# A change to a kernel

A Trainium2 kernel in raw Bass. Each change is traced through the code before it is run; then its result is given, and at the end why.

## The inputs

From the reference program:

~~~python
kernel_name = 'mk_hybrid_d1_jaxref_r8_7beba3'
~~~

The reference program's inputs, by name, type and shape:

~~~text
L0_attn_a_x: float32 [1, 2048, 128]
L0_attn_a_w_qkv: float32 [128, 3072]
L0_attn_a_w_gates: float32 [128, 16]
L0_attn_a_w_out: float32 [1024, 128]
L0_attn_b_wq_w: float32 [128, 128]
L0_attn_b_wq_b: float32 [128]
L0_attn_b_wk_w: float32 [128, 128]
L0_attn_b_wk_b: float32 [128]
L0_attn_b_wv_w: float32 [128, 128]
L0_attn_b_wv_b: float32 [128]
L0_attn_b_wo_w: float32 [128, 128]
L0_attn_b_wo_b: float32 [128]
L0_ffn_Wg_s: float32 [256, 128]
L0_ffn_Wu_s: float32 [256, 128]
L0_ffn_Wd_s: float32 [128, 256]
L0_ffn_Wg: float32 [8, 256, 128]
L0_ffn_Wu: float32 [8, 256, 128]
L0_ffn_Wd: float32 [8, 128, 256]
L0_ffn_Wr: float32 [8, 128]
L0_ffn_rb: float32 [8]
~~~

## The kernel

This version passes the check below. Parts that the changes do not touch are left out, as marked.

~~~python
from contextlib import ExitStack
import concourse.bass as bass
from concourse import mybir
F32 = mybir.dt.float32
F32R = mybir.dt.float32r
ACT = mybir.ActivationFunctionType
ALU = mybir.AluOpType
AX = mybir.AxisListType
P = 128
T = 2048
BLK = 512
NB = T // BLK
NT = T // P
EPS = 1e-5
H = 16
DH = 64
PAIRS = H // 2
SOFTCAP = 50.0
KT_PER_BLK = BLK // P
def spread(full, diagonal):
    n, out = len(full) + len(diagonal), []
    ends = [-(-(i + 1) * n // len(diagonal)) - 1 for i in range(len(diagonal))]
    full, diagonal = iter(full), iter(diagonal)
    for i in range(n):
        out.append(next(diagonal) if i in ends else next(full))
    return out
def steps_of_a_pair():
    full = lambda qb: [(qb, j) for j in range(KT_PER_BLK * qb)]
    diagonal = lambda qb: [(qb, KT_PER_BLK * qb + i) for i in range(KT_PER_BLK)]
    steps = []
    for qb in range(1, NB - 1):
        steps += spread(full(qb), diagonal(qb))
    a, b = diagonal(NB - 1), diagonal(0)
    return steps + spread(full(NB - 1), [a[0], b[0], a[1], a[2], b[1], a[3]]) + b[2:]
STEPS = steps_of_a_pair()
NS = len(STEPS)
PLACE = {qb: (qb - 1) % NB for qb in range(NB)}
DIAG = [j >= KT_PER_BLK * qb for qb, j in STEPS]
# ... lines 39 to 45 stand in the diff
class Semaphores:
    def __init__(self, nc, ctx):
        self.nc, self.ctx, self.of = nc, ctx, {}
    def __call__(self, part, name):
        if (part, name) not in self.of:
            self.of[part, name] = self.ctx.enter_context(self.nc.semaphore(f"{part}_{name}"))
        return self.of[part, name]
    def clear(self, *parts):
        with self.nc.Block() as block:
            @block.gpsimd
            def _(pool):
                for (part, _), semaphore in self.of.items():
                    if part in parts:
                        pool.sem_clear(semaphore)
def wait(eng, semaphore, value):
    if not isinstance(value, int) or value > 0:
        eng.wait_ge(semaphore, value)
def layer_norm(nc, sems, x, xn, x_hi, x_lo, name, parts=True):
    Q = P // NB
    with ExitStack() as ctx:
        sb = lambda n, s, d=F32: ctx.enter_context(nc.sbuf_tensor(f"{name}_{n}", s, d))
        sem = lambda n: sems("ln", n)
        mean_of = sb("mean_of", [P, P])
        pick = sb("pick", [P, NB, P])
        eps = sb("eps", [P, 1])
        centred = sb("centred", [P, T])
        squared = sb("squared", [P, T])
        std = sb("std", [P, BLK])
        rstd = sb("rstd", [P, BLK])
        mean = ctx.enter_context(nc.psum_tensor(f"{name}_mean", [P, NB, BLK], F32))
        var = ctx.enter_context(nc.psum_tensor(f"{name}_var", [P, BLK], F32))
        spread = ctx.enter_context(nc.psum_tensor(f"{name}_spread", [P, NB - 1, BLK], F32))
        const_ready, zero_ready, mean_ready, centred_ready = sem("const_ready"), sem("zero_ready"), sem("mean_ready"), sem("centred_ready")
        squared_ready, var_ready, std_ready = sem("squared_ready"), sem("var_ready"), sem("std_ready")
        rstd_ready, spread_ready, xn_ready, hi_ready = sem("rstd_ready"), sem("spread_ready"), sem("xn_ready"), sem("hi_ready")
        block = ctx.enter_context(nc.Block())
        @block.gpsimd
        def _(pool):
            nc.gpsimd.memset(mean_of[:], 1.0 / P).then_inc(const_ready, 1)
            nc.gpsimd.memset(eps[:], EPS).then_inc(const_ready, 1)
            nc.gpsimd.memset(pick[:], 0.0).then_inc(zero_ready, 1)
            pool.wait_ge(zero_ready, 1)
            for b in range(NB):
                nc.gpsimd.memset(pick[b * Q:b * Q + 1, b], 1.0).then_inc(const_ready, 1)
        @block.tensor
        def _(pe):
            pe.wait_ge(const_ready, 2)
            for b in range(NB):
                nc.tensor.matmul(mean[:, b], mean_of[:], x[:, blk(b)], start=True, stop=True).then_inc(mean_ready, 1)
            pe.wait_ge(squared_ready, NB)
            for b in range(NB):
                nc.tensor.matmul(var[b * Q:(b + 1) * Q], mean_of[:, 0:Q], squared[:, blk(b)], start=True, stop=True).then_inc(var_ready, 1)
            pe.wait_ge(const_ready, 2 + NB)
            pe.wait_ge(rstd_ready, 1)
            for b in range(NB):
                if b == NB - 1:
                    pe.wait_ge(xn_ready, 1)
                nc.tensor.matmul(spread[:, b % (NB - 1)], pick[:, b], rstd[:], start=True, stop=True).then_inc(spread_ready, 1)
        @block.scalar
        def _(act):
            act.wait_ge(const_ready, 2)
            for b in range(NB):
                act.wait_ge(centred_ready, b + 1)
                nc.scalar.activation(squared[:, blk(b)], centred[:, blk(b)], ACT.Square).then_inc(squared_ready, 1)
            act.wait_ge(var_ready, NB)
            nc.scalar.activation(std[:], var[:], ACT.Sqrt, bias=eps[:, 0:1]).then_inc(std_ready, 1)
            for b in range(NB if parts else 0):
                act.wait_ge(xn_ready, b + 1)
                nc.scalar.copy(x_hi[:, blk(b)], xn[:, blk(b)]).then_inc(hi_ready, 1)
        @block.vector
        def _(dve):
            for b in range(NB):
                dve.wait_ge(mean_ready, b + 1)
                nc.vector.tensor_tensor(centred[:, blk(b)], x[:, blk(b)], mean[:, b], ALU.subtract).then_inc(centred_ready, 1)
            dve.wait_ge(std_ready, 1)
            nc.vector.reciprocal(rstd[:], std[:]).then_inc(rstd_ready, 1)
            for b in range(NB):
                dve.wait_ge(spread_ready, b + 1)
                nc.vector.tensor_tensor(xn[:, blk(b)], centred[:, blk(b)], spread[:, b % (NB - 1)], ALU.mult).then_inc(xn_ready, 1)
                if b > 0 and parts:
                    dve.wait_ge(hi_ready, b)
                    nc.vector.tensor_tensor(x_lo[:, blk(b - 1)], xn[:, blk(b - 1)], x_hi[:, blk(b - 1)].bitcast(F32), ALU.subtract)
            if parts:
                dve.wait_ge(hi_ready, NB)
                nc.vector.tensor_tensor(x_lo[:, blk(NB - 1)], xn[:, blk(NB - 1)], x_hi[:, blk(NB - 1)].bitcast(F32), ALU.subtract)
def values_and_gates(nc, sems, xn, x_hi, x_lo, w_qkv, w_gates, v_dram, gate_dram):
    VD = H * DH
    HALF = VD // 2
    RV = 4
    NPS = 6
    with ExitStack() as ctx:
        sb = lambda n, s, d=F32: ctx.enter_context(nc.sbuf_tensor(f"vg_{n}", s, d))
        sem = lambda n: sems("vg", n)
        wv = sb("wv", [P, VD])
        wv_hi = sb("wv_hi", [P, VD], F32R)
        wv_lo = sb("wv_lo", [P, VD], F32R)
        wg = sb("wg", [P, H])
        v_tile = sb("v_tile", [P, RV, VD])
        gate = sb("gate", [H, T])
        v_ps = ctx.enter_context(nc.psum_tensor("vg_v_ps", [P, NPS, BLK], F32))
        g_ps = ctx.enter_context(nc.psum_tensor("vg_g_ps", [H, 2, BLK], F32))
        w_loaded, wg_loaded, hi_ready, split_ready = sem("w_loaded"), sem("wg_loaded"), sem("hi_ready"), sem("split_ready")
        v_computed, v_copied_act, v_copied_dve = sem("v_computed"), sem("v_copied_act"), sem("v_copied_dve")
        g_computed, g_ready, stored = sem("g_computed"), sem("g_ready"), sem("stored")
        v_stored = [sem(f"v_stored{i}") for i in range(RV)]
        block = ctx.enter_context(nc.Block())
        @block.sync
        def _(sp):
            sp.dma_start(wv[:], w_qkv[:, 2 * VD:3 * VD]).then_inc(w_loaded, 16)
            sp.dma_start(wg[:], w_gates).then_inc(wg_loaded, 16)
            for t in range(NT):
                sp.wait_ge(v_copied_act, t + 1)
                sp.wait_ge(v_copied_dve, t + 1)
                sp.dma_start(v_dram[:, :, t, :].rearrange("a p d -> p a d"),
                             v_tile[:, t % RV].rearrange("p (a d) -> p a d", a=PAIRS)).then_inc(v_stored[t % RV], 16)
            sp.wait_ge(g_ready, NB)
            sp.dma_start(gate_dram.rearrange("a h t -> (a h) t"), gate[:]).then_inc(stored, 16)
            for stored_of in v_stored:
                sp.wait_ge(stored_of, 16 * NT // RV)
            sp.wait_ge(stored, 16)
        @block.tensor
        def _(pe):
            pe.wait_ge(split_ready, 1)
            for t in range(NT):
                for half in range(2):
                    n = 2 * t + half
                    if n >= NPS:
                        pe.wait_ge(v_copied_act if half == 0 else v_copied_dve, (n - NPS) // 2 + 1)
                    out, cols = v_ps[:, n % NPS], blk(half, HALF)
                    nc.tensor.matmul(out, x_hi[:, blk(t, P)], wv_hi[:, cols], start=True, stop=False)
                    nc.tensor.matmul(out, x_hi[:, blk(t, P)], wv_lo[:, cols], start=False, stop=False)
                    nc.tensor.matmul(out, x_lo[:, blk(t, P)], wv_hi[:, cols], start=False, stop=True).then_inc(v_computed, 1)
            pe.wait_ge(wg_loaded, 16)
            for b in range(NB):
                if b >= 2:
                    pe.wait_ge(g_ready, b - 1)
                nc.tensor.matmul(g_ps[:, b % 2], wg[:], xn[:, blk(b)], start=True, stop=True).then_inc(g_computed, 1)
        @block.scalar
        def _(act):
            for t in range(NT):
                act.wait_ge(v_computed, 2 * t + 1)
                if t >= RV:
                    act.wait_ge(v_stored[t % RV], 16 * (t // RV))
                nc.scalar.copy(v_tile[:, t % RV, 0:HALF], v_ps[:, (2 * t) % NPS]).then_inc(v_copied_act, 1)
            for b in range(NB):
                act.wait_ge(g_computed, b + 1)
                nc.scalar.activation(gate[:, blk(b)], g_ps[:, b % 2], ACT.Sigmoid).then_inc(g_ready, 1)
        @block.vector
        def _(dve):
            dve.wait_ge(w_loaded, 16)
            nc.vector.tensor_copy(wv_hi[:], wv[:]).then_inc(hi_ready, 1)
            dve.wait_ge(hi_ready, 1)
            nc.vector.tensor_tensor(wv_lo[:], wv[:], wv_hi[:].bitcast(F32), ALU.subtract).then_inc(split_ready, 1)
            for t in range(NT):
                dve.wait_ge(v_computed, 2 * t + 2)
                if t >= RV:
# ... lines 202 to 214 stand in the diff
        sem = lambda n: sems("at", n)
        w_y = sb("w_y", [P, P])
        w_raw = sb("w_raw", [P, WQK])
        w_hi = sb("w_hi", [P, WQK], F32R)
        w_lo = sb("w_lo", [P, WQK], F32R)
        q_hi = [[sb(f"q_hi{a}{h}", [P, T], F32R) for h in range(2)] for a in range(2)]
        q_lo = [[sb(f"q_lo{a}{h}", [P, T], F32R) for h in range(2)] for a in range(2)]
        k_hl = [[sb(f"k_hl{a}{h}", [P, T], F32R) for h in range(2)] for a in range(2)]
        v = [sb(f"v{a}", [P, NT, P]) for a in range(2)]
        capped = sb("capped", [P, 2, 2, BLK])
        probs = sb("probs", [P, RING, 2, BLK])
        psums = [sb(f"psums{a}", [P, 2, BLK]) for a in range(2)]
        ones = sb("ones", [P, 32])
        causal = sb("causal", [P, 2, P])
        den_row = sb("den_row", [2 * 32, 2, BLK])
        out_t = [sb(f"out_t{a}", [P, T]) for a in range(2)]
        factor_b = sb("factor_b", [P, T])
        den_r = sb("den_r", [P, 2 * T // P])
        gate_r = sb("gate_r", [P, 2 * T // P])
        rden = sb("rden", [P, 2 * T // P])
        factor = sb("factor", [P, 2 * T // P])
        scores = psum("scores", [P, 2, 2, BLK])
        o_ps = psum("o_ps", [P, 2, BLK])
        proj_ps = psum("proj_ps", [P, BLK])
        den_ps = psum("den_ps", [2 * 32, BLK])
# ... lines 240 to 246 stand in the diff
        den_stored = [sem(f"den_stored{i}") for i in range(2)]
        den_loaded, rden_ready, factor_ready = sem("den_loaded"), sem("rden_ready"), sem("factor_ready")
        factor_stored, factor_loaded, normed, y_computed = sem("factor_stored"), sem("factor_loaded"), sem("normed"), sem("y_computed")
        w_y_loaded, y_added = sem("w_y_loaded"), sem("y_added")
        block = ctx.enter_context(nc.Block())
        def run_pairs(eng, pair):
            pair(0, 0, False)
            pair(1, 1, False)
            with eng.Fori(1, PAIRS // 2 - 1) as i:
                pair(i * 2, 0, False)
# ... lines 257 to 262 stand in the diff
            for qb in sorted(range(NB), key=lambda qb: PLACE[qb]):
                if LAST[qb] + lag == n and not (isinstance(p, int) and p == PAIRS):
                    yield p, a, qb
                if LAST[qb] + lag - NS == n and not is_first(p):
                    yield p - 1, 1 - a, qb
        def queries(n):
            qb, j = STEPS[n]
            first = max(qb * BLK, j * P)
            return first, (qb + 1) * BLK - first, first - qb * BLK
        @block.sync
# ... lines 273 to 282 stand in the diff
                for stored in den_stored:
                    sp.wait_ge(stored, p * (16 * NB // 2))
                shape = dict(c=2 * T // P)
                sp.dma_start(den_r[:], den_dram[bass.ds(before, 1), 1:3].rearrange("a h (p c) -> (a h p) c", **shape)).then_inc(den_loaded, 16)
                sp.dma_start(gate_r[:], gate_dram[bass.ds(before, 1)].rearrange("a h (p c) -> (a h p) c", **shape)).then_inc(den_loaded, 16)
                wait(sp, y_computed, (p - 1) * NB)
                sp.dma_start(w_y[:], w_out[bass.ds(before * P, P)]).then_inc(w_y_loaded, 16)
                sp.wait_ge(factor_ready, p)
                sp.dma_start(factor_dram.rearrange("h (p c) -> (h p) c", **shape), factor[:]).then_inc(factor_stored, 16)
                sp.wait_ge(factor_stored, p * 16)
                for h in range(2):
                    sp.dma_start(factor_b[h * DH:(h + 1) * DH, :], factor_dram[h:h + 1].broadcast_to([DH, T])).then_inc(factor_loaded, 16)
            def store_denominators(p, qb):
                sp.wait_ge(den_copied, p * NB + PLACE[qb] + 1)
                buffer = PLACE[qb] % 2
                sp.dma_start(den_dram[bass.ds(p, 1), 1:3, blk(qb)].rearrange("a h t -> (a h) t"),
                             den_row[0:33:32, buffer]).then_inc(den_stored[buffer], 16)
            def pair(p, a, last):
                before = p - 1
                if not last:
                    sp.wait_ge(w_split, p + 1)
                    load_weights(p + 1)
                    wait(sp, pv_done, p * NS)
                    sp.wait_ge(v_loaded, p * 16 + 16)
                    load_values(p + 1, 1 - a)
# ... lines 308 to 317 stand in the diff
            sp.wait_ge(factor_stored, 16 * PAIRS)
            for stored in den_stored:
                sp.wait_ge(stored, 16 * NB // 2 * PAIRS)
        @block.tensor
        def _(pe):
            def scores_of(g, a, n):
                first, width, _ = queries(n)
                wait(pe, tanh_done, g - 1)
                for h in range(2):
                    keys = k_hl[a][h][:, blk(STEPS[n][1], P)]
                    out = scores[:, n % 2, h, 0:width]
                    nc.tensor.matmul(out, keys, q_hi[a][h][:, first:first + width], start=True, stop=False)
                    last = nc.tensor.matmul(out, keys, q_lo[a][h][:, first:first + width], start=False, stop=True)
                last.then_inc(scores_ready, 1)
            def outputs_of(p, g, a, n):
                qb, j = STEPS[n]
                _, width, at = queries(n)
                if DIAG[n]:
                    pe.wait_ge(masked, p * ND + sum(DIAG[:n]) + 1)
                else:
                    pe.wait_ge(exp_done, g + 1)
                bank = PLACE[qb] % 2
                if j == 0:
                    wait(pe, out_copied, p * NB + PLACE[qb] - 1)
                for h in range(2):
                    last = nc.tensor.matmul(o_ps[h * DH:(h + 1) * DH, bank, at:BLK], v[a][:, j, h * DH:(h + 1) * DH],
                                            probs[:, n % RING, h, 0:width], start=(j == 0), stop=(n == LAST[qb]),
                                            skip_group_check=True)
                last.then_inc(pv_done, 1)
            def project(u, out):
                w, b = u // NB, u % NB
                cols, xs = blk(w, P), blk(b)
                nc.tensor.matmul(out, w_hi[:, cols], x_hi[:, xs], start=True, stop=False)
                nc.tensor.matmul(out, w_hi[:, cols], x_lo[:, xs], start=False, stop=False)
                nc.tensor.matmul(out, w_lo[:, cols], x_hi[:, xs], start=False, stop=True).then_inc(proj_computed, 1)
            def denominators(p, a, qb):
                pe.wait_ge(summed, p * NS + LAST[qb] + 1)
                wait(pe, den_copied, p * NB + PLACE[qb])
                for h in range(2):
                    last = nc.tensor.matmul(den_ps[h * 32:(h + 1) * 32], ones[:], psums[PLACE[qb] % 2][:, h], start=True, stop=True)
                last.then_inc(den_computed, 1)
            def output_projection(p, b, last):
                if not last:
                    pe.wait_ge(proj_ready, (p + 1) * UNITS + sum(at < n_of_y[b] for at in PROJ_AT))
                wait(pe, y_added, (p - 1) * NB + b)
                if b == 0:
                    pe.wait_ge(w_y_loaded, p * 16)
                pe.wait_ge(normed, (p - 1) * NB + b + 1)
                nc.tensor.matmul(proj_ps[:], w_y[:], factor_b[:, blk(b)], start=True, stop=True).then_inc(y_computed, 1)
            n_of_y = {b: n for n, b in Y_AT.items()}
            def pair(p, a, last):
                for n in range(NS):
                    g = p * NS + n
                    if n + 2 < NS:
                        scores_of(g + 2, a, n + 2)
# ... lines 373 to 378 stand in the diff
                        if n == min(PROJ_AT):
                            pe.wait_ge(w_split, p + 2)
                        wait(pe, proj_ready, (p + 1) * UNITS + PROJ_AT[n])
                        wait(pe, y_added, (p - 1) * NB + sum(at < n for at in Y_AT))
                        project(PROJ_AT[n], proj_ps[:])
                    if n in Y_AT and not is_first(p):
                        output_projection(p, Y_AT[n], last)
                    for block_done in due(p, a, n, DEN_LAG):
                        denominators(*block_done)
                    if n > 0:
                        outputs_of(p, g - 1, a, n - 1)
                    elif not is_first(p):
                        outputs_of(p - 1, g - 1, 1 - a, NS - 1)
            pe.wait_ge(init_ready, 2)
            pe.wait_ge(w_split, 1)
            for u in range(UNITS):
# ... lines 395 to 400 stand in the diff
            run_pairs(pe, pair)
            outputs_of(PAIRS - 1, PAIRS * NS - 1, 1, NS - 1)
            for n in range(NS):
                for block_done in due(PAIRS, 0, n, DEN_LAG):
                    denominators(*block_done)
            for b in range(NB):
                output_projection(PAIRS, b, True)
        @block.scalar
        def _(act):
            def tanh(g, n):
                width = queries(n)[1]
                act.wait_ge(scores_ready, g + 1)
                wait(act, exp_done, g - 1)
                nc.scalar.activation(capped[:, n % 2, :, 0:width], scores[:, n % 2, :, 0:width], ACT.Tanh,
                                     scale=DH ** -0.5 / SOFTCAP).then_inc(tanh_done, 1)
            def exp(g, n):
                width = queries(n)[1]
                act.wait_ge(tanh_done, g + 1)
                wait(act, pv_done, g + 1 - RING)
                wait(act, summed, g + 1 - RING)
                nc.scalar.activation(probs[:, n % RING, :, 0:width], capped[:, n % 2, :, 0:width], ACT.Exp,
                                     scale=SOFTCAP).then_inc(exp_done, 1)
            def pair(p, a, last):
                for n in range(NS):
                    g = p * NS + n
                    if not (last and n == NS - 1):
                        tanh(g + 1, (n + 1) % NS)
                    exp(g, n)
# ... lines 429 to 435 stand in the diff
                                 scale=DH ** -0.5 / SOFTCAP).then_inc(tanh_done, 1)
            run_pairs(act, pair)
        @block.gpsimd
        def _(pool):
            def mask(p, g, n):
                pool.wait_ge(exp_done, g + 1)
                tile = probs[:, n % RING, :, 0:P]
                nc.gpsimd.tensor_tensor(tile, tile, causal[:], ALU.mult).then_inc(masked, 1)
            def normalise(p, a, b):
                if b == 0:
                    pool.wait_ge(factor_loaded, p * 32)
                    pool.wait_ge(out_copied, p * NB)
                part = factor_b[:, blk(b)]
                nc.gpsimd.tensor_tensor(part, out_t[1 - a][:, blk(b)], part, ALU.mult).then_inc(normed, 1)
            def pair(p, a, last):
                for n in range(NS):
                    if DIAG[n]:
                        mask(p, p * NS + n, n)
                    if n in NORM_AT and not is_first(p):
                        normalise(p, a, NORM_AT[n])
            nc.gpsimd.memset(ones[:], 1.0).then_inc(init_ready, 1)
            nc.gpsimd.memset(causal[:], 1.0).then_inc(init_ready, 1)
            pool.wait_ge(init_ready, 2)
            nc.gpsimd.affine_select(out=causal[:], in_=causal[:], pattern=[[0, 2], [1, P]], compare_op=ALU.is_ge, fill=0.0,
                                    base=0, channel_multiplier=-1).then_inc(init_ready, 1)
            pool.wait_ge(init_ready, 3)
            run_pairs(pool, pair)
            for b in range(NB):
                normalise(PAIRS, 0, b)
        @block.vector
        def _(dve):
            def sum_probs(p, g, n):
                qb, j = STEPS[n]
                _, width, at = queries(n)
                if DIAG[n]:
                    dve.wait_ge(masked, p * ND + sum(DIAG[:n]) + 1)
                else:
                    dve.wait_ge(exp_done, g + 1)
                new, total = probs[:, n % RING, :, 0:width], psums[PLACE[qb] % 2][:, :, at:BLK]
                if j == 0:
                    wait(dve, den_computed, p * NB + PLACE[qb] - 1)
                    nc.vector.tensor_copy(total, new).then_inc(summed, 1)
                else:
                    dve.wait_ge(summed, g)
                    nc.vector.tensor_tensor(total, total, new, ALU.add).then_inc(summed, 1)
            def split_weights(p):
                dve.wait_ge(w_loaded, p * (16 * NW) + 16 * NW)
                wait(dve, proj_computed, p * UNITS)
                nc.vector.tensor_copy(w_hi[:], w_raw[:]).then_inc(w_hi_ready, 1)
                dve.wait_ge(w_hi_ready, p + 1)
# ... lines 486 to 502 stand in the diff
                    wait(dve, normed, (p - 1) * NB)
                nc.vector.tensor_copy(out_t[a][:, blk(qb)], o_ps[:, PLACE[qb] % 2]).then_inc(out_copied, 1)
            def copy_denominators(p, a, qb):
                place = PLACE[qb]
                dve.wait_ge(den_computed, p * NB + place + 1)
                wait(dve, den_stored[place % 2], (p * (NB // 2) + place // 2) * 16)
                nc.vector.tensor_copy(den_row[:, place % 2], den_ps[:]).then_inc(den_copied, 1)
            def add_outputs(p, b):
                dve.wait_ge(y_computed, (p - 1) * NB + b + 1)
                nc.vector.tensor_tensor(x[:, blk(b)], x[:, blk(b)], proj_ps[:], ALU.add).then_inc(y_added, 1)
            def factors(p):
                dve.wait_ge(den_loaded, p * 32)
                nc.vector.reciprocal(rden[:], den_r[:]).then_inc(rden_ready, 1)
                dve.wait_ge(rden_ready, p)
                wait(dve, factor_stored, (p - 1) * 16)
                nc.vector.tensor_tensor(factor[:], rden[:], gate_r[:], ALU.mult).then_inc(factor_ready, 1)
            def pair(p, a, last):
                for n in range(NS):
                    sum_probs(p, p * NS + n, n)
                    if not last:
                        if n == SPLIT_AT:
                            split_weights(p + 1)
                        if n in PROJ_AT:
                            if n == min(PROJ_AT):
                                wait(dve, scores_ready, p * NS)
                            split_projection((p + 1) * UNITS + PROJ_AT[n], 1 - a, PROJ_AT[n], proj_ps[:])
                    if n == FACTOR_AT and not is_first(p):
                        factors(p)
                    if n in Y_AT and not is_first(p):
                        add_outputs(p, Y_AT[n])
                    finish(p, a, n)
            def finish(p, a, n):
                for block_done in due(p, a, n, OUT_LAG):
                    copy_outputs(*block_done)
                for block_done in due(p, a, n, DEN_COPY_LAG):
                    copy_denominators(*block_done)
            split_weights(0)
            for u in range(UNITS):
                split_projection(u, 0, u, scores[:, u // 2 % 2, u % 2], by_act=True)
            run_pairs(dve, pair)
            for n in range(NS):
                finish(PAIRS, 0, n)
            factors(PAIRS)
            for b in range(NB):
                add_outputs(PAIRS, b)
ROUTED = 8
EXPERTS = 1 + ROUTED
TOP_K = 2
HID = 256
CHUNKS = HID // P
UPB = EXPERTS * CHUNKS
RH = 6
RG = 3
LEAD = 3
def load_experts(nc, sems, wg_t, wu_t, wd_t, wgu_hi, wgu_lo, wd_hi, wd_lo):
    R = 3
    with ExitStack() as ctx:
        sem = lambda n: sems("le", n)
        wgu = ctx.enter_context(nc.sbuf_tensor("le_wgu", [P, R, 2, HID], F32))
        wd = ctx.enter_context(nc.sbuf_tensor("le_wd", [P, R, CHUNKS, P], F32))
        loaded = [sem(f"loaded{i}") for i in range(R)]
        hi_ready, split = sem("hi_ready"), sem("split")
        block = ctx.enter_context(nc.Block())
        @block.sync
        def _(sp):
            for e in range(EXPERTS):
                if e >= R:
                    sp.wait_ge(split, 2 * (e - R + 1))
                r = e % R
                sp.dma_start(wgu[:, r, 0], wg_t[e]).then_inc(loaded[r], 16)
                sp.dma_start(wgu[:, r, 1], wu_t[e]).then_inc(loaded[r], 16)
                sp.dma_start(wd[:, r], wd_t[e].rearrange("(c i) h -> i c h", c=CHUNKS)).then_inc(loaded[r], 16)
        @block.vector
        def _(dve):
            for e in range(EXPERTS):
                r = e % R
# ... lines 579 to 582 left out
                nc.vector.tensor_tensor(wgu_lo[:, e], wgu[:, r], wgu_hi[:, e].bitcast(F32), ALU.subtract).then_inc(split, 1)
                dve.wait_ge(hi_ready, 2 * e + 2)
                nc.vector.tensor_tensor(wd_lo[:, e], wd[:, r], wd_hi[:, e].bitcast(F32), ALU.subtract).then_inc(split, 1)
def route(nc, sems, xn, wr_t, rb, cw_dram, name):
    with ExitStack() as ctx:
        sb = lambda n, s, d=F32: ctx.enter_context(nc.sbuf_tensor(f"{name}_{n}", s, d))
        sem = lambda n: sems("rt", n)
# ... lines 590 to 594 left out
        before = sb("before", [P, E, E])
# ... lines 596 to 604 left out
        loaded, const_ready, before_ready, ident_ready = sem("loaded"), sem("const_ready"), sem("before_ready"), sem("ident_ready")
        logits_computed, logits_ready, probs_ready = sem("logits_computed"), sem("logits_ready"), sem("probs_ready")
        compared, step, cw_ready, cw_turned, cw_copied, stored = sem("compared"), sem("step"), sem("cw_ready"), sem("cw_turned"), sem("cw_copied"), sem("stored")
# ... lines 608 to 627 left out
        def _(pe):
            pe.wait_ge(loaded, 32)
            for t in range(NT):
                mm = nc.tensor.matmul(logits_ps[:, t], xn[:, blk(t, P)], wr[:], start=True, stop=True)
# ... lines 632 to 660 left out
def experts(nc, sems, x, x_hi, x_lo, wgu_hi, wgu_lo, wd_hi, wd_lo, cw_dram, name):
    with ExitStack() as ctx:
        sb = lambda n, s, d=F32: ctx.enter_context(nc.sbuf_tensor(f"{name}_{n}", s, d))
        sem = lambda n: sems("ex", n)
# ... lines 665 to 673 left out
        cw_loaded = [sem(f"cw_loaded{e}") for e in range(EXPERTS)]
        gate_ready, up_ready, silu_ready, hid_ready = sem("gate_ready"), sem("up_ready"), sem("silu_ready"), sem("hid_ready")
        hi_ready, lo_ready, down_ready, scaled, added = sem("hi_ready"), sem("lo_ready"), sem("down_ready"), sem("scaled"), sem("added")
# ... lines 677 to 683 left out
        def _(sp):
            def load(b, e):
                sp.dma_start(cw[:, e], cw_dram[e:e + 1, bass.ds(b * BLK, BLK)].broadcast_to([P, BLK])).then_inc(cw_loaded[e], 16)
# ... lines 687 to 693 left out
        def _(pe):
            def gate_up(b, i):
                e, c = i // CHUNKS, i % CHUNKS
                wait(pe, hid_ready, b * UPB + i - RG + 1)
                xs_hi, xs_lo = x_hi[:, bass.ds(b * BLK, BLK)], x_lo[:, bass.ds(b * BLK, BLK)]
                for which, out, ready in ((0, gate_ps, gate_ready), (1, up_ps, up_ready)):
                    out = out[:, i % RG]
                    hi, lo = wgu_hi[:, e, which, blk(c, P)], wgu_lo[:, e, which, blk(c, P)]
                    nc.tensor.matmul(out, hi, xs_hi, start=True, stop=False)
                    nc.tensor.matmul(out, hi, xs_lo, start=False, stop=False)
                    nc.tensor.matmul(out, lo, xs_hi, start=False, stop=True).then_inc(ready, 1)
            def down(b, e):
                wait(pe, scaled, b * EXPERTS + e)
                for c in range(CHUNKS):
                    i = e * CHUNKS + c
                    hi, lo = wd_hi[:, e, c], wd_lo[:, e, c]
                    wait(pe, hi_ready, b * UPB + i + 1)
                    nc.tensor.matmul(down_ps[:, 0], hi, hid_hi[:, i % RH], start=(c == 0), stop=False)
                    nc.tensor.matmul(down_ps[:, 0], lo, hid_hi[:, i % RH], start=False, stop=False)
                    wait(pe, lo_ready, b * UPB + i + 1)
                    mm = nc.tensor.matmul(down_ps[:, 0], hi, hid_lo[:, i % RH], start=False, stop=(c == CHUNKS - 1))
                mm.then_inc(down_ready, 1)
            def body(b, first, last):
                for i in range(UPB):
                    if i + LEAD < UPB:
                        gate_up(b, i + LEAD)
                    elif not last:
# ... lines 721 to 727 left out
        def _(act):
# ... lines 729 to 732 left out
            def body(b, first, last):
                for i in range(UPB):
                    if i + 1 < UPB:
                        silu_of(b, i + 1)
                    elif not last:
# ... lines 738 to 740 left out
                    nc.scalar.copy(hid_hi[:, i % RH], hid[:, i % RG]).then_inc(hi_ready, 1)
# ... lines 742 to 744 left out
        def _(dve):
# ... lines 746 to 756 left out
            def body(b, first, last):
                for i in range(UPB):
                    if i + 1 < UPB:
                        hidden(b, i + 1)
                    elif not last:
# ... lines 762 to 764 left out
                    nc.vector.tensor_tensor(hid_lo[:, i % RH], hid[:, i % RG], hid_hi[:, i % RH].bitcast(F32), ALU.subtract).then_inc(lo_ready, 1)
# ... lines 766 to 769 left out
                if last:
# ... lines 771 to 774 left out
        def _(pool):
            for b in range(NB):
                for e in range(EXPERTS):
                    xs = x[:, blk(b)]
# ... lines 779 to 781 left out
HB = 16
# ... lines 783 to 787 left out
def linear_attention(nc, sems, x, xn, wq_t, wk_t, wv_t, wo_t, bq, bq_groups, bk, bk_groups, bv, bo):
    with ExitStack() as ctx:
        sb_in = lambda c, n, s, d=F32: c.enter_context(nc.sbuf_tensor(f"la_{n}", s, d))
        sb = lambda n, s, d=F32: sb_in(ctx, n, s, d)
        psum = lambda c, n, s: c.enter_context(nc.psum_tensor(f"la_{n}", s, F32))
        sem = lambda n: sems("la", n)
# ... lines 794 to 804 left out
        const_ready, rep_loaded, w_loaded, w_rep_ready = sem("const_ready"), sem("rep_loaded"), sem("w_loaded"), sem("w_rep_ready")
        wo_loaded, own_lo_ready, own_ready, own_st_ready = sem("wo_loaded"), sem("own_lo_ready"), sem("own_ready"), sem("own_st_ready")
        qk_computed, qk_hi_ready, lo_ready, kv_computed, kv_ready = sem("qk_computed"), sem("qk_hi_ready"), sem("lo_ready"), sem("kv_computed"), sem("kv_ready")
        units = [(b, kind, g) for b in range(NB) for kind, g in [("q_t", 0)] + [(kind, g) for g in range(GROUPS) for kind in "qk"]]
        NU = len(units)
        lo_steps = [sum({"q_t": 0, "q": 1, "k": 2}[kind] for _, kind, _ in units[:n + 1]) for n in range(NU)]
        BANKS = 6
        with ExitStack() as c:
# ... lines 813 to 831 left out
            def _(sp):
                for i, src in enumerate((wq_t, wk_t, wv_t)):
                    sp.dma_start(w_nat[:, i], src).then_inc(w_loaded, 16)
                sp.dma_start(bq_c[:], bq.unsqueeze(1)).then_inc(rep_loaded, 16)
                for i, src in enumerate((bq_groups, bk_groups)):
                    for r in range(STACK):
                        sp.dma_start(bias_rep[r * PAD:(r + 1) * PAD, i], src).then_inc(rep_loaded, 16)
                for i, src in enumerate((bk, bv)):
                    sp.dma_start(bkv_r[:, i], src.unsqueeze(0).broadcast_to([P, P])).then_inc(rep_loaded, 16)
# ... lines 841 to 846 left out
            def _(pe):
                pe.wait_ge(w_loaded, 16 * 3)
                for n, (b, kind, g) in enumerate(units):
# ... lines 850 to 855 left out
                    nc.tensor.matmul(qk_ps[:, n % BANKS], w, xn[:, blk(b)], start=True, stop=True).then_inc(qk_computed, 1)
                for t in range(NT):
                    if t >= 2:
                        pe.wait_ge(kv_ready, t - 1)
                    nc.tensor.matmul(kv_ps[:, t % 2, 0:2 * P], xn[:, blk(t, P)], w_nat[:, 1:3].rearrange("p w d -> p (w d)"),
                                     start=True, stop=True).then_inc(kv_computed, 1)
            @block.scalar
            def _(act):
                act.wait_ge(rep_loaded, 16 * (4 + 2 * STACK))
                for n, (b, kind, g) in enumerate(units):
                    act.wait_ge(qk_computed, n + 1)
                    if kind == "q_t":
                        out, bias = q_t[:, blk(b)], bq_c[:, 0:1]
                    else:
                        out, bias = (q_st if kind == "q" else k_st)[:, g, blk(b)], bias_rep[:, "qk".index(kind), g:g + 1]
                    nc.scalar.activation(out, qk_ps[:, n % BANKS], ACT.Identity, bias=bias).then_inc(qk_hi_ready, 1)
            @block.vector
            def _(dve):
                dve.wait_ge(w_loaded, 16 * 3)
# ... lines 875 to 880 left out
                for n, (b, kind, g) in enumerate(units):
# ... lines 882 to 884 left out
                    rows = [slice(2 * PAD, P)] if kind == "q" else [slice(PAD, 2 * PAD), slice(3 * PAD, P)]
                    for r in rows:
                        part = (q_st if kind == "q" else k_st)[r, g, blk(b)]
                        nc.vector.scalar_tensor_tensor(out=part, in0=qk_ps[r, n % BANKS], scalar=bias_rep[r, "qk".index(kind), g:g + 1],
                                                       in1=part.bitcast(F32), op0=ALU.add, op1=ALU.subtract).then_inc(lo_ready, 1)
# ... lines 890 to 893 left out
        scores_ready, scores_copied, q_x_ready, masked_ready = sem("scores_ready"), sem("scores_copied"), sem("q_x_ready"), sem("masked_ready")
        sums_ready, state_ready, out_ready, out_copied, y_ready, y_added = sem("sums_ready"), sem("state_ready"), sem("out_ready"), sem("out_copied"), sem("y_ready"), sem("y_added")
        state_zeroed = sem("state_zeroed")
        PER_Y = BLK // P
        with ExitStack() as c:
# ... lines 899 to 901 left out
            scores = psum(c, "scores", [P, HB, P])
# ... lines 903 to 907 left out
            def _(pe):
                def scores_of(t):
                    pe.wait_ge(q_x_ready, t + 1)
                    for g in range(GROUPS):
                        if t > 0:
                            pe.wait_ge(scores_copied, (t - 1) * SB + g + 1)
                        nc.tensor.matmul(scores[:, g * PER_G:(g + 1) * PER_G], k_st[:, g, blk(t, P)], q_x[:, t % 2, g],
                                         start=True, stop=True).then_inc(scores_ready, 1)
                def outputs_of(t):
# ... lines 917 to 920 left out
                    for g in range(GROUPS):
                        nc.tensor.matmul(out_ps[:, t % 2, g], state[:, t % 2, g * PER_G:(g + 1) * PER_G].rearrange("p h d -> p (h d)"),
                                         q_t[:, blk(t, P)], start=(g == 0), stop=False, skip_group_check=True)
# ... lines 924 to 951 left out
            def _(act):
                for t in range(NT):
                    for g in range(GROUPS):
# ... lines 955 to 957 left out
                        heads = slice(g * PER_G, (g + 1) * PER_G)
                        nc.scalar.copy(masked[:, t % 2, heads], scores[:, heads]).then_inc(scores_copied, 1)
# ... lines 960 to 968 left out
            def _(dve):
                def spread(t):
# ... lines 971 to 973 left out
                    nc.vector.tensor_tensor(q_x[:, t % 2], q_st[:, :, blk(t, P)].bitcast(F32).unsqueeze(2).broadcast_to(shape),
                                            own_st[:].unsqueeze(1).unsqueeze(3).broadcast_to(shape), ALU.mult).then_inc(q_x_ready, 1)
                def add(b):
                    dve.wait_ge(y_ready, b + 1)
                    nc.vector.scalar_tensor_tensor(out=x[:, blk(b)], in0=y_ps[:], scalar=bo_c[:, 0:1], in1=x[:, blk(b)],
# ... lines 979 to 982 left out
                for t in range(NT):
# ... lines 984 to 995 left out
                    nc.vector.tensor_copy(out_t[b % 2][:, :, blk(t % PER_Y, P)], out_ps[:, t % 2]).then_inc(out_copied, 1)
# ... lines 997 to 999 left out
def program(nc, x_t, w_qkv, w_gates, w_out, wq_t, bq, wk_t, bk, wv_t, bv, wo_t, bo, bq_groups, bk_groups, wg_t, wu_t, wd_t, wr_t, rb, out_t):
# ... lines 1001 to 1006 left out
    with ExitStack() as ctx:
# ... lines 1008 to 1017 left out
        with ExitStack() as c:
            x_hi, x_lo = parts_in(c, "a")
            with nc.sbuf_tensor("xn_a", [P, T], F32) as xn:
                layer_norm(nc, sems, x, xn, x_hi, x_lo, "ln_a")
                values_and_gates(nc, sems, xn, x_hi, x_lo, w_qkv, w_gates, v_dram, gate_dram)
            softcap_attention(nc, sems, x, x_hi, x_lo, w_qkv, w_out, v_dram, gate_dram, den_dram, factor_dram)
# ... lines 1024 to 1045 left out
def kernel(**inputs):
# ... lines 1047 to 1051 left out
    both = lambda n: turn(np.concatenate([a[f"ffn_{n}_s"][None], a[f"ffn_{n}"]]))
    arrays = {"x_t": turn(a["attn_a_x"][0]), "w_qkv": a["attn_a_w_qkv"], "w_gates": a["attn_a_w_gates"], "w_out": a["attn_a_w_out"]}
# ... lines 1054 to 1066 left out
~~~

## The check

Each version is built for the chip and then run in the instruction-level simulator with its race detector on. The run must end, and the outputs must be finite and agree with the reference within bounds. A version can fail by a data race, a semaphore race, a deadlock, NaN or inf, wrong values, a read of memory that it has not written, or a refusal by the build. The simulator fills memory that was never written with NaN and refuses most reads of bytes that still belong to an earlier tile.

## Change 1, to the kernel above

~~~diff
--- before.py
+++ after.py
@@ -39,7 +39,7 @@
 ND = sum(DIAG)
 LAST = [max(n for n in range(NS) if STEPS[n][0] == qb) for qb in range(NB)]
 assert sorted(range(NB), key=lambda qb: LAST[qb]) == sorted(range(NB), key=lambda qb: PLACE[qb])
-UNITS = 4 * NB
+UNITS = 2 * NB
 RING = 4
 def blk(b, n=BLK):
     return slice(b * n, (b + 1) * n)
@@ -202,13 +202,13 @@
                     dve.wait_ge(v_stored[t % RV], 16 * (t // RV))
                 nc.vector.tensor_copy(v_tile[:, t % RV, HALF:VD], v_ps[:, (2 * t + 1) % NPS]).then_inc(v_copied_dve, 1)
 def softcap_attention(nc, sems, x, x_hi, x_lo, w_qkv, w_out, v_dram, gate_dram, den_dram, factor_dram):
-    WQK = 4 * P
-    PROJ_AT = {4 + 2 * u: u for u in range(UNITS)}
+    WQK = 2 * P
+    PROJ_AT = {4 + 3 * u: u for u in range(UNITS)}
     OUT_LAG, DEN_LAG, DEN_COPY_LAG = 2, 2, 3
     SPLIT_AT, FACTOR_AT = 2, 9
     NORM_AT = {17 + 2 * b: b for b in range(NB)}
     Y_AT = {19 + 2 * b: b for b in range(NB)}
-    NW = 4
+    NW = 2
     with ExitStack() as ctx:
         sb = lambda n, s, d=F32: ctx.enter_context(nc.sbuf_tensor(f"at_{n}", s, d))
         psum = lambda n, s: ctx.enter_context(nc.psum_tensor(f"at_{n}", s, F32))
@@ -240,7 +240,7 @@
         init_ready = sem("init_ready")
         w_loaded, w_hi_ready, w_split = sem("w_loaded"), sem("w_hi_ready"), sem("w_split")
         proj_computed, proj_hi_ready, proj_ready = sem("proj_computed"), sem("proj_hi_ready"), sem("proj_ready")
-        v_loaded = sem("v_loaded")
+        v_loaded, q_doubled = sem("v_loaded"), sem("q_doubled")
         scores_ready, tanh_done, exp_done, masked = sem("scores_ready"), sem("tanh_done"), sem("exp_done"), sem("masked")
         pv_done, summed, out_copied = sem("pv_done"), sem("summed"), sem("out_copied")
         den_computed, den_copied = sem("den_computed"), sem("den_copied")
@@ -257,6 +257,8 @@
                 pair(i * 2 + 1, 1, False)
             pair(PAIRS - 2, 0, False)
             pair(PAIRS - 1, 1, True)
+        def rows_of(h):
+            return slice(h * DH, (h + 1) * DH)
         def is_first(p):
             return isinstance(p, int) and p == 0
         def due(p, a, n, lag):
@@ -273,10 +275,11 @@
         def _(sp):
             def load_weights(p):
                 for which in range(2):
-                    for twice in range(2):
-                        dst = w_raw[:].rearrange("p (w h c d) -> p w h c d", w=2, h=2, c=2)[:, which, :, twice]
-                        src = w_qkv[:, bass.ds(p * P + which * H * DH, P)].rearrange("p (h d) -> p h d", h=2)
-                        sp.dma_start(dst, src).then_inc(w_loaded, 16)
+                    sp.dma_start(w_raw[:, blk(which, P)], w_qkv[:, bass.ds(p * P + which * H * DH, P)]).then_inc(w_loaded, 16)
+            def double_queries(a):
+                for q in (q_hi[a], q_lo[a]):
+                    for h in range(2):
+                        sp.dma_start(q[h][rows_of(1 - h), :].bitcast(F32), q[h][rows_of(h), :].bitcast(F32)).then_inc(q_doubled, 16)
             def load_values(p, a):
                 sp.dma_start(v[a][:], v_dram[bass.ds(p, 1)].rearrange("a p t d -> (a p) t d")).then_inc(v_loaded, 16)
             def factors(p, before):
@@ -308,10 +311,15 @@
                 if not is_first(p):
                     store_denominators(before, 0)
                     factors(p, before)
+                if not last:
+                    sp.wait_ge(proj_ready, p * UNITS + UNITS + NB)
+                    double_queries(1 - a)
                 for qb in range(1, NB):
                     store_denominators(p, qb)
             load_weights(0)
             load_values(0, 0)
+            sp.wait_ge(proj_ready, NB)
+            double_queries(0)
             run_pairs(sp, pair)
             store_denominators(PAIRS - 1, 0)
             factors(PAIRS, PAIRS - 1)
@@ -373,6 +381,7 @@
                     elif not last:
                         if n + 2 == NS:
                             pe.wait_ge(proj_ready, (p + 2) * UNITS)
+                            pe.wait_ge(q_doubled, (p + 2) * 64)
                             pe.wait_ge(v_loaded, (p + 2) * 16)
                         scores_of(g + 2, 1 - a, n + 2 - NS)
                     if n in PROJ_AT and not last:
@@ -395,6 +404,7 @@
                 wait(pe, proj_ready, u - 3)
                 project(u, scores[:, u // 2 % 2, u % 2])
             pe.wait_ge(proj_ready, UNITS)
+            pe.wait_ge(q_doubled, 64)
             pe.wait_ge(v_loaded, 16)
             scores_of(0, 0, 0)
             scores_of(1, 0, 1)
@@ -429,7 +439,9 @@
             for u in range(UNITS):
                 act.wait_ge(proj_computed, u + 1)
                 w, b = u // NB, u % NB
-                nc.scalar.copy((q_hi if w < 2 else k_hl)[0][w % 2][:, blk(b)], scores[:, u // 2 % 2, u % 2]).then_inc(proj_hi_ready, 1)
+                for h in range(2):
+                    leading = nc.scalar.copy((q_hi, k_hl)[w][0][h][rows_of(h), blk(b)], scores[rows_of(h), u // 2 % 2, u % 2])
+                leading.then_inc(proj_hi_ready, 1)
             act.wait_ge(scores_ready, 1)
             width = queries(0)[1]
             nc.scalar.activation(capped[:, 0, :, 0:width], scores[:, 0, :, 0:width], ACT.Tanh,
@@ -486,17 +498,17 @@
                 nc.vector.tensor_tensor(w_lo[:], w_raw[:], w_hi[:].bitcast(F32), ALU.subtract).then_inc(w_split, 1)
             def split_projection(count, a, u, out, by_act=False):
                 w, b = u // NB, u % NB
-                h = w % 2
-                hi = (q_hi if w < 2 else k_hl)[a][h][:, blk(b)]
+                hi = [(q_hi, k_hl)[w][a][h][rows_of(h), blk(b)] for h in range(2)]
+                lo = [q_lo[a][h][rows_of(h), blk(b)] if w == 0 else k_hl[a][h][rows_of(1 - h), blk(b)] for h in range(2)]
                 if not by_act:
                     dve.wait_ge(proj_computed, count + 1)
-                    nc.vector.tensor_copy(hi, out).then_inc(proj_hi_ready, 1)
+                    for h in range(2):
+                        leading = nc.vector.tensor_copy(hi[h], out[rows_of(h)])
+                    leading.then_inc(proj_hi_ready, 1)
                 dve.wait_ge(proj_hi_ready, count + 1)
-                if w < 2:
-                    nc.vector.tensor_tensor(q_lo[a][h][:, blk(b)], out, hi.bitcast(F32), ALU.subtract).then_inc(proj_ready, 1)
-                else:
-                    rest = k_hl[a][h][DH:P, blk(b)]
-                    nc.vector.tensor_tensor(rest, out[DH:P], rest.bitcast(F32), ALU.subtract).then_inc(proj_ready, 1)
+                for h in range(2):
+                    rest = nc.vector.tensor_tensor(lo[h], out[rows_of(h)], hi[h].bitcast(F32), ALU.subtract)
+                rest.then_inc(proj_ready, 1)
             def copy_outputs(p, a, qb):
                 dve.wait_ge(pv_done, p * NS + LAST[qb] + 1)
                 if PLACE[qb] == 0:
~~~

### Trace

1. The diff, hunk by hunk.
- `UNITS` goes from 16 to 8.
- `WQK` goes from 512 to 256 columns (`w_raw`, `w_hi`, `w_lo` shrink). `PROJ_AT` goes from stride 2 to stride 3. `NW` goes from 4 to 2. `Y_AT`, `NORM_AT` and the lags stay.
- New semaphore `q_doubled`; new helper `rows_of`.
- `load_weights` becomes two DMAs. `double_queries` adds four SBUF-to-SBUF DMAs over `q_hi` and `q_lo`.
- SP's `pair` and prologue wait on `proj_ready` and call `double_queries`.
- PE waits `q_doubled` at (p + 2) * 64, and at 64 at the start.
- ACT's prologue does two half copies from `scores` per unit.
- `split_projection` works on 64-partition halves.

2. Weight columns and loads. The old layout duplicated each head in both 64-row halves. Now unit w=0 covers q for both heads and w=1 covers k, with head h in output rows 64h to 64h+63. `w_raw[:, blk(which, P)]` writes columns 0:128 and 128:256, all 256, before `split_weights` reads them. The wait `p * (16 * NW) + 16 * NW` is 32 for p=0, which matches two DMAs of 16. The next load waits `w_split` at p + 1. This closes.

3. Does the score product stay the same? `q_hi[a][h]` has head h in `rows_of(h)` and its copy in `rows_of(1 - h)`. `k_hl[a][h]` has the leading part in `rows_of(h)` and the rest in `rows_of(1 - h)`, written by `lo = ... k_hl[a][h][rows_of(1 - h), ...]`. The contraction gives k_hi·q + k_lo·q in either order of halves, so the values agree. Every row of all four q buffers and both k buffers has a writer.

4. Operands of the half instructions. `rest` reads one PSUM input and one SBUF input, both starting at partition 64h, and writes SBUF at 64(1-h) for k. The Trainium skill's VectorE page limits an instruction to one PSUM tensor input and its cross-quadrant hang needs two SBUF inputs; here there is one of each. The copies have one input. The doubling DMAs are plain fp32 copies on both sides through `bitcast(F32)`, so no cast is asked of the SP queue. Nothing here is refused on the printed lines.

5. Does the increment on the second half cover the first? In both copy loops the two instructions are neighbours on one engine and the second carries the increment. The skill's PSUM page describes the ScalarE and VectorE queues as strict FIFO. The consumer waits on the later instruction's completion, and the halves write disjoint rows. No failure is visible here.

6. Doubling order. SP at pair p waits `p * UNITS + UNITS + NB`, for p=0 that is 12: the eight units of pair 0 plus four q units of pair 1. All leading and low q halves have then landed. Are old readers of buffer 1-a gone? DVE at `n == min(PROJ_AT)` waits `scores_ready` at p * NS before writing, so pair p-1's score matmuls are finished. PE waits (p + 2) * 64; with four DMAs per pair that is the complete total, 128 after pair 0's call, so no partial count can pass. The next doubling follows much later. This closes.

7. Can SP's new wait make a cycle? With NS = 40, u=3 is at n=13. Before it, SP passes `factors`, whose `factor_ready` comes from DVE at n=9. After it come the denominator stores. DVE's `copy_denominators` for place 0 (LAST 7) is at n=10 and needs only earlier pairs' `den_stored`; place 2 is far later. PE and DVE reach n=13 without SP's later stores. No cycle.

8. New `PROJ_AT` positions: 4, 7, 10, 13, 16, 19, 22, 25 for u = 0..7. `Y_AT` positions: 19, 21, 23, 25. Previously the former were all even and the latter odd; now 19 (u=5, b=0) and 25 (u=7, b=3) appear in both. Both users write the one bank `proj_ps`. Is reuse ordered inside one step?

9. PE at p=1, n=19. `project(5, proj_ps[:])` runs first, after `proj_ready` at 2 * 8 + 5 = 21. Then `output_projection(1, 0, False)` runs. It waits `proj_ready` at `(p + 1) * UNITS + sum(at < n_of_y[b] for at in PROJ_AT)`. The positions strictly below 19 are 4, 7, 10, 13, 16, so the value is again 16 + 5 = 21, already met. Unit 5's own split would be count 22. The matmul `nc.tensor.matmul(proj_ps[:], w_y[:], factor_b[...], start=True, ...)` is therefore not held for unit 5's reader.

10. Do its other waits order DVE? `y_added` at 0 is nothing. `w_y_loaded` at 16 is SP's load, before n=9's factors end. `normed` at 1 comes from Pool at n=17, which waits `factor_loaded` and `out_copied`, both from DVE work before n=19. Pool's masks depend on `exp_done`, and ACT's `summed` wait trails by RING = 4. None needs DVE's `split_projection(21, ...)` at n=19.

11. DVE at n=19 waits `proj_computed` at 22, then reads `out[rows_of(h)]` twice for the copies and twice for the subtractions, all from `proj_ps`. PE's overwriting matmul is next on its queue, while those four reads run. Nothing orders them: same bank, all quadrants. The skill's PSUM page says a TensorE write and a VectorE read in one bank and quadrant at once is a collision the chip does not arbitrate.

12. The same at n=25: u=7 and b=3, where the sum counts 7 positions and needs 8. The non-colliding places hold: at n=22 PE waits `y_added` for the two blocks before, and at n=21 the count is 6, covering unit 5. Pair 0 skips the output projection, and the final pair skips `project`, so the first exposure is pair 1.

13. Weighing. Layout, doubling and semaphore totals hold. The unordered overwrite of `proj_ps` at n=19 of pair 1 exists on every schedule as a missing order; wrong q or k values would be only its consequence. No deadlock precedes it. The forecast is a data race on `proj_ps`, between PE's output projection and DVE's split.

Verdict before the run: it fails with a data race (chance of passing: 4 in 100).

### Result

The version failed with a data race.

~~~text
PsumBankConflict: PSUM bank conflict (core 0): DVE READ(at_proj_ps) and the earlier PE WRITE(at_proj_ps) both use PSUM bank 6, partitions 0-31, and nothing orders them: the earlier instruction is PE instruction #553 and engine DVE is only synchronized with PE instructions through #552.
Prior Instruction I-1399 :  PE Matmult wait:S[at_normed]>=1 out=[dt.float32@at_proj_ps_set:[[512, 128], [1, 512]]] in=[dt.float32@at_factor_b_set:[[2048, 128], [1, 512]], dt.float32@at_w_y_set:[[128, 128], [1, 128]]] start_tensor_calc=True stop_tensor_calc=True tile_size=(128, 128) tile_position=(0, 0)  update:S[at_y_computed]++1
Current Instruction I-6025 : DVE TensorCopy wait:S[at_proj_computed]>=22 out=[dt.float32r@at_k_hl00_set+512:[[2048, 64], [1, 512]]] in=[dt.float32@at_proj_ps_set:[[512, 64], [1, 512]]] 
~~~

## Trying a fix

Step 11 found it, with steps 8 to 10. PE #553 is the `at_normed` >= 1 matmul; I-6025 is unit 5's DVE copy after `at_proj_computed` >= 22. `at < n_of_y[b]` omits the coincident projection unit. Inclusive counting supplies unit 5's and unit 7's missing wait.

~~~diff
--- before.py
+++ after.py
@@ -367,5 +367,5 @@
             def output_projection(p, b, last):
                 if not last:
-                    pe.wait_ge(proj_ready, (p + 1) * UNITS + sum(at < n_of_y[b] for at in PROJ_AT))
+                    pe.wait_ge(proj_ready, (p + 1) * UNITS + sum(at <= n_of_y[b] for at in PROJ_AT))
                 wait(pe, y_added, (p - 1) * NB + b)
                 if b == 0:
~~~

In pair 1 the waits become 22 at step 19 and 24 at step 25; at 21 and 23 they stay 22 and 23. DVE runs `split_projection` before `add_outputs`, and its `sum_probs` needs no later PE work, so no cycle appears. The opposite direction is held by `y_added`. The remaining risk is a fault beyond this first stop, perhaps in the doubling DMAs, whose waits and totals recount correctly. Chance of passing: 91 in 100.

The patched version passed the check.

The pass confirms that the inclusive count orders both shared positions in the simulator; the patched version was not run on a chip. It cures the fault: PE now waits for DVE's split of the unit projected in the same step. It forbids only a start of that output projection before the split has finished with the bank, and such a start was never safe. Doubling and the new spacing stay, and the printed code shows no other place to mend.

## Why change 1 failed

The deciding rule, in the Trainium skill's PSUM page, is that two engines must be ordered on one bank and quadrant. Before the change the `PROJ_AT` positions were even and the `Y_AT` positions odd, so they never met and the strict comparison sufficed. By that page a chip would be harmed: an overlap raises `PSUM_COLLISION`, and colliding reads mostly get wrong data.

The trace in hindsight. The forecast was right. Steps 8, 9 and 11 decided it, and the message bears out the first exposure in pair 1 that step 12 gave. Step 4 names the wrong page: the limit of one PSUM tensor input stands on the PSUM page, not on the VectorE page. Step 13 speaks of wrong q or k values, but the exposed units 5 and 7 both have w = 1, so only k values could be spoiled.

The half-tile copies, the doubling DMAs and their totals of 64 per pair, closed in steps 2 to 7, also stand in the patched version. Its pass settles them for the simulator only. Step 12 named n=25 as a second exposure; the failing run stopped before reaching it, and in the patched version the wait there is 24. No deciding step rested on left-out lines.

To carry over. When a change moves the step positions of two users of one PSUM bank, list both position sets and recount every wait built from `at < n`; at a shared position the strict count omits the unit issued just before in the same step.
